# A change to a kernel

A Trainium2 kernel in raw Bass. Each change is traced through the code before it is run; then its result is given, and at the end why.

## The kernel

This version passes the check below. Parts that the changes do not touch are left out, as marked.

~~~python
from contextlib import ExitStack
import concourse.bass as bass
from concourse import mybir
F32 = mybir.dt.float32
BF16 = mybir.dt.bfloat16
F16 = mybir.dt.float16
I32 = mybir.dt.int32
ALU = mybir.AluOpType
ACT = mybir.ActivationFunctionType
AX = mybir.AxisListType
P = 128
CH = 128
# ... lines 13 to 15 left out
WIN = max(WINS)
# ... lines 17 to 21 left out
class Line:
    def __init__(self, eng, sem):
        self.eng, self.sem, self.n, self.off = eng, sem, 0, 0
    def __call__(self, ins):
        ins.then_inc(self.sem, 1)
        self.n += 1
    def sync(self):
        self.eng.wait_ge(self.sem, self.off + self.n)
# ... lines 30 to 38 left out
def build(nc, a, out):
    N, D = a["x"].shape
    E = a["src"].shape[0]
    assert D == P
    PN = divisor(N, P)
    NT = N // PN
    assert NT % 4 == 1 and NT % 5 == 0
    NB = NT // 5
    BT = 5
# ... lines 48 to 51 left out
    QG = divisor(G, P)
    KR = G // QG
    NCH = G * GC
# ... lines 55 to 57 left out
    RESTS = [w - 1 for w in WINS]
# ... lines 59 to 65 left out
    BANKS = 4
    EARLY0, EARLY_PER = 26, 4
    EARLY = (2 * STEPS - EARLY0) * EARLY_PER
    PD = PN + 1
    assert PD <= P and CHECKED > 0 and QS > 1 and NT // 2 + 6 < 4 * QS
    assert max(RESTS) * NT <= 512 and all(w % 2 == 0 for w in KWS) and NT * WIN < 2048
    AW = N + WIN
# ... lines 73 to 78 left out
    LAYERS = a["L2_gnn_W1"].shape[0]
    FW = P + 2
    X0 = P
    LOW = 2048.0
    TOP = 16384.0
    SPANS, j0 = [], 0
    while j0 < NT:
        left = NT - j0
        n = 4 if left > 5 else (left + 1) // 2 if left > 2 else left
        SPANS.append((j0, n))
        j0 += n
    NC = len(SPANS)
    SPANS3, j0 = [], 0
    for _, n in reversed(SPANS):
        SPANS3.append((j0, n))
        j0 += n
    READY = (24, 36, 46)
    WHOLE = EARLY // (2 * NT)
    PART = EARLY % (2 * NT) // 2
# ... lines 98 to 105 stand in the diff
            return ctx.enter_context(nc.sbuf_tensor(name, shape, dt))
        def sem(name):
            return ctx.enter_context(nc.semaphore(name))
        def dram(name, shape, dt):
            return nc.dram_tensor(name, shape, dt).ap()
        RW = KR * GE
        OHW = -(-KWP // 64) * 64
        IOW = sum(KWS[:3]) + P
        SRW = max(RW, HC * P // 2)
        FTW = (STEPS + 1) * 16
        ADJ = sb("ADJ", [P, NT, AW], BF16)
# ... lines 117 to 122 left out
        WB = sb("WB", [P, max(4 * P + 6 * NT, 3 * P + 18 * NT)], F32)
# ... lines 124 to 127 left out
        IDF = sb("IDF", [P, P], F32)
        IDB = sb("IDB", [P, P], BF16)
# ... lines 130 to 133 left out
        SFG = sb("SFG", [P, 4, P], F32)
        SF, SG = SFG[:, 0:2, :], SFG[:, 2:4, :]
        HID = SFG[:, :, :].rearrange("p q n -> p (q n)")
# ... lines 137 to 147 left out
        PS = ctx.enter_context(nc.psum_tensor("PS", [P, 8, 512], F32))
        at = [0]
# ... lines 150 to 178 left out
        ONEB = small(1).bitcast(BF16)[:, 0:1]
# ... lines 180 to 212 left out
        PIECES = [Zf[:, NCH + t * P:NCH + (t + 1) * P] for t in range(12)] + \
# ... lines 214 to 217 left out
        PIECES = [v.bitcast(F16).rearrange("p (q f) -> p q f", q=2) for v in PIECES]
# ... lines 219 to 222 left out
        ZSLOT = [HID[:, k * P:(k + 1) * P] for k in range(4)]
        FD = STW[:, 0:FTW].bitcast(I32)
        FPREV = ADJ[:, NT - 1, 1024:1024 + 2 * FTW].bitcast(I32)
        FDIF = ADJ[:, NT - 2, 1024:1024 + 2 * FTW].bitcast(F32)
        FCUR = ADJ[:, NT - 3, 1024:1024 + 2 * FTW].bitcast(F32)
        assert FTW <= 4 * P and 1024 + 2 * FTW <= XT0
        DT = HPf[:, NT * FW + 4 * P:NT * FW + 6 * P].bitcast(BF16)
        GZ = HPf[:, NT * FW:NT * FW + 5 * P]
        PIECE = BT * PN
        ROWP = HPf[:, NT * FW:NT * FW + PIECE]
        JUNK = HPb[:, 2 * (NT * FW + PIECE):2 * (NT * FW + PIECE) + PIECE]
        ABSW, HOPB = WL1[:, 0, :], WL1[:, 2, :]
        GAT, LOS = (HPf[:, NT * FW + k * 4 * P:NT * FW + (k + 1) * 4 * P] for k in range(2))
# ... lines 236 to 241 stand in the diff
        q1_d = dram("q1_d", [NT, PN, P], F32)
        deg_d, flag_d = dram("deg_d", [NT, N], BF16), dram("flag_d", [NT], F32)
        di_d, s1_d = (dram(n, [N], F32) for n in ("di_d", "s1_d"))
        AG = [PS[:, 0, :], PS[:, 1, :]]
        TP, P1, P2, P3 = (PS[:, b, :] for b in (2, 3, 4, 5))
        RB = [PS[:, 4:6, :].rearrange("p b c -> p (b c)"), PS[:, 6:8, :].rearrange("p b c -> p (b c)")]
        WPS = [PS[:, b, :] for b in range(BANKS)]
        ACC0 = [PS[:, b, 0:n * PN] for b, (_, n) in zip((4, 6, 7, 0, 4, 6, 7), SPANS)]
        CPS = [PS[:, 4, :], PS[:, 5, :]]
        s_in, s_w1, s_w, s_x, s_base, s_const, s_pad, s_rows = (sem("s_" + n) for n in
                                                          ("in", "w1", "w", "x", "base", "const", "pad", "rows"))
        s_dve0, s_dve1, s_act1, s_pool0 = (sem(n) for n in ("s_dve0", "s_dve1", "s_act1", "s_pool0"))
        s_rowt, s_rowc = sem("s_rowt"), sem("s_rowc")
        s_frow, s_fsum = (sem("s_f%d" % k) for k in range(2))
        s_flag, s_flag2 = sem("s_flag"), sem("s_flag2")
        s_oh = sem("s_oh")
        s_ohx = sem("s_ohx")
        s_mv = sem("s_mv")
        s_add = sem("s_add")
        s_bline = sem("s_bline")
        s_goh, s_gox, s_gline, s_glo, s_gpool = (sem("s_g" + n) for n in ("oh", "ox", "line", "lo", "pool"))
        s_lox, s_lom, s_lod, s_loc = (sem("s_lo" + n) for n in "xmdc")
        s_lol = [sem(f"s_lol{k}") for k in range(2)]
        s_adj = sem("s_adj")
        PHASES = {"L0": "zt ez d1 rg d2 z ex dg", "L1a": "d1 rg d2 z", "L1b": "lo tr x", "L2": "d1 rg d2 z",
                  "L3a": "d1 tr z y ht tt he d0 y0", "L3b": "lo y", "L3c": "lo tr x z", "L3d": ""}
        ev = {p: {n: sem(f"{p}_{n}") for n in ("agg red hi hp " + more).split()}
              for p, more in PHASES.items()}
        for n in ("lo", "tr", "x"):
            ev["L3d"][n] = ev["L3c"][n]
        s_ln = [[sem(f"ln{k}_{m}") for m in range((3, 3, 5, 4)[k])] for k in range(4)]
# ... lines 273 to 279 stand in the diff
        s_q1b, s_y0 = sem("s_q1b"), sem("s_y0")
        s_q1, s_q1l = sem("s_q1"), sem("s_q1l")
        s_dout, s_dib, s_inv = sem("s_dout"), sem("s_dib"), sem("s_inv")
        s_dt, s_home = sem("s_dt"), sem("s_home")
        s_first = sem("s_first")
        credited = [s for p in PHASES for n, s in ev[p].items() if not (p == "L3d" and n in ("lo", "tr", "x"))] + [s_y, s_y0, s_q1, s_q1l,
# ... lines 286 to 289 left out
        def bcast(v, n=P):
            return v.rearrange("(o n) -> o n", o=1).broadcast_to([n, v.shape[0]])
# ... lines 292 to 301 left out
        def program(role, e):
# ... lines 303 to 318 left out
            if act:
# ... lines 320 to 323 left out
                e.dma_start(WL1[:, 2], bcast(a["L1_gnn_b2"])).then_inc(s_w, 16)
# ... lines 325 to 327 left out
                e.dma_start(BB[:, :], bcast(a["L0_gnn_b2"])).then_inc(s_w, 16)
                e.dma_start(EPS0, bcast(a["L0_gnn_eps"])).then_inc(s_w, 16)
# ... lines 330 to 338 left out
            if pool:
# ... lines 340 to 355 left out
                line(e.affine_select(out=IDF[:, :], in_=IDF[:, :], compare_op=ALU.not_equal, fill=1.0,
                                     base=0, pattern=[[-1, P]], channel_multiplier=1))
# ... lines 358 to 517 left out
            if pe:
                e.wait_ge(s_const, 2)
                e.wait_ge(s_rows, 1)
                for n, (_, src, bank) in enumerate(tables):
                    s3 = src.rearrange("p (k h e) -> p k h e", k=KR, h=GC)
                    for h in range(GC):
                        if h:
                            e.wait_ge(s_rowc, 2 * n + 1)
                        for k in range(KR):
                            mm = e.transpose(PS[:, bank, k * QG:(k + 1) * QG], s3[0:QG, k, h, :], IDF[0:QG, 0:QG])
# ... lines 528 to 607 left out
        def quick_build(role, e, after):
# ... lines 609 to 739 left out
            if role == "pe":
# ... lines 741 to 743 left out
                def early_sum(k):
# ... lines 745 to 751 left out
                    mm = e.matmul(ACC0[c], PIECES[t][0:PN, q, :], ADJ[0:PN, t, j0 * PN:(j0 + nt) * PN],
# ... lines 753 to 755 left out
                def half(n):
# ... lines 757 to 762 left out
                    for g in range(HG):
# ... lines 764 to 767 left out
                        for c in range(GC):
# ... lines 769 to 771 left out
                            if joined:
                                to = WPS[(group - 1) % BANKS][:, 0:before * NT].rearrange("p (t d) -> p t d", t=NT)
                                mm = e.matmul(to[:, :, bass.ds(places[g], 1)].rearrange("p t o -> p (t o)"), lhs,
# ... lines 775 to 800 left out
            if role == "act":
# ... lines 802 to 804 left out
                def half(n, between, first=0, last=HG):
                    q, h = n // (2 * QS), n % 2
                    vals = [e.snap(r, min_val=0, max_val=N) for r in regs[h]]
                    for g in range(first, last):
# ... lines 809 to 813 left out
                        for part, (t0, t1) in enumerate(((0, NT // 2), (NT // 2, NT))):
                            e.wait_ge(s_mv, moved(group) + part - 1)
                            to = ADJ[0:PD, t0:t1, bass.ds(vals[g] + 1, RESTS[q])]
# ... lines 817 to 845 left out
        def general_build(role, e):
            KV = GW * NT
            ACC = PS[:, 0, 0:KV]
# ... lines 849 to 854 left out
            if role == "dve":
# ... lines 856 to 874 left out
                for w in line.loop(GWN, 3):
# ... lines 876 to 885 left out
                    acc = ACC[0:PD].rearrange("p (d t) -> p t d", t=NT)
# ... lines 887 to 937 left out
        def layers(role, e, general, line):
# ... lines 939 to 954 left out
            if dve:
# ... lines 956 to 963 left out
                def first_diagonal():
                    e.tensor_tensor(diag[:, 0:n], diag[:, 0:n], ones[:, 0:n], ALU.add).then_inc(s_adj, 1)
                e.tensor_tensor(diag[:, n:], diag[:, n:], ones[:, n:], ALU.add).then_inc(s_adj, 1)
                e.tensor_tensor(last, last, IDB[0:PN, 0:PN], ALU.add).then_inc(s_adj, 1)
# ... lines 968 to 979 left out
            def low_part(ph, b, n, z=None):
                done(ev[ph]["hi"], n)
                zb, hi, lo = block(b)
                e.scalar_tensor_tensor(out=lo, in0=hi, scalar=-1.0 if ph in ONE_SUM else -LOW,
                                       in1=zb if z is None else z, op0=ALU.mult, op1=ALU.add)\
                 .then_inc(ev[ph]["hp"], 1)
# ... lines 986 to 990 left out
            def first_of(v, c, spans=SPANS):
                return v[:, 0:spans[c][1] * PN]
            def rows_of(v, c, spans=SPANS):
                n = spans[c][1]
                return v[0:PN, 0:n * P].rearrange("p (t f) -> p t f", f=P)
            def tiles_of(c, spans=SPANS):
                j0, n = spans[c]
                return range(j0, j0 + n)
            def sums(g, c, bank=0):
                return [first_of(PS[:, bank + 2 * (g % 2) + q, :], c) for q in range(2)]
            def each(v, c, spans=SPANS):
                j0, n = spans[c]
                return v[0:PN, j0:j0 + n].rearrange("p (t o) -> p t o", o=1).broadcast_to([PN, n, P])
            def sum_tiles(E_, H, c, accs, turned, group, before, spans=SPANS):
                j0, nt = spans[c]
# ... lines 1006 to 1018 stand in the diff
                        with e.Fori(0, NT) as t:
                            remainder_landed(group, j * NT + t + 1)
                            for q in range(2):
                                mm = e.matmul(accs[q][:, (j - j0) * PN:(j - j0 + 1) * PN],
                                              H[0:PN, bass.ds(t, 1), q, 0:P].rearrange("p o f -> p (o f)"),
                                              LOT[0:PN, 0:PN], start=False, stop=True, skip_group_check=True)
                            mm.then_inc(s_lom, 1)
                    e.wait_ge(s_lom, (group * NT + j0 + nt) * NT + 1)
                    e.sem_inc(E_["agg"], 1)
                else:
                    mm.then_inc(E_["agg"], 1)
            def turn_back(E_, c, off=0):
                done(E_["red"], c + 1)
                done(E_["x"], off + c)
                for m in range(SPANS[c][1]):
                    mm = e.transpose(PS[0:PN, 6, m * P:(m + 1) * P], GAT[:, m * PN:(m + 1) * PN], IDF[:, :])
                mm.then_inc(E_["tr"], 1)
# ... lines 1036 to 1041 left out
            E1, E1b, E2 = ev["L1a"], ev["L1b"], ev["L2"]
            s_stat1, s_sd1, s_rs1 = s_ln[1]
            ZT, HIDP, OUTP, DEGP = (PS[:, b, :] for b in (2, 3, 5, 1))
# ... lines 1045 to 1066 left out
            if sp:
# ... lines 1068 to 1076 left out
                for c, (j0, nt) in enumerate(SPANS):
                    cols = slice(j0 * PN, (j0 + nt) * PN)
                    k = degree_landed(c, 0) - 32
                    if c == 0:
                        parts = ((Zf[:, 4 * P:], 4, 2), (Zf[:, 3 * NCH:], 6, 2))
                        if general:
                            parts = ((Zf, 0, 4),) + parts
# ... lines 1084 to 1086 left out
                    e.dma_start(deg_d[:, cols].rearrange("(o t) d -> o t d", o=1), ADJ[PN:PD, :, cols]).then_inc(s_dt, 16)
                    e.wait_ge(s_dt, k + 16)
                    done(E0["dg"], DG * c)
                    e.dma_start(DT[0:NT, 0:nt * PN], deg_d[:, cols]).then_inc(s_dt, 16)
                    e.wait_ge(s_dt, k + 32)
                    if general:
                        done(E0["dg"], DG * c + 1)
                        e.dma_start(DT[0:NT, 0:nt * PN],
                                    lo_d[PN:PD, :, cols].rearrange("o t d -> (o t) d")).then_inc(s_dt, 16)
# ... lines 1096 to 1219 left out
            if pe:
# ... lines 1221 to 1225 left out
                def outputs0(c, m):
# ... lines 1227 to 1229 left out
                    for k in range(SPANS[c][1]):
                        mm = e.matmul(OUTP[0:PN, k * P:(k + 1) * P], HID[:, k * PN:(k + 1) * PN],
# ... lines 1232 to 1243 left out
                def turned_z(c):
                    done(E0["ez"], c)
                    for k, j in enumerate(tiles_of(c)):
                        for q in range(2):
                            mm = e.matmul(ZT[:, k * PN:(k + 1) * PN], PIECES[j][0:PN, q, :], IDB[0:PN, 0:PN],
                                          start=(q == 0), stop=(q == 1))
                    mm.then_inc(E0["zt"], 1)
                def degrees(c):
                    if c:
                        e.wait_ge(s_stat1, c)
                    for p in range(DG):
                        e.wait_ge(s_dt, degree_landed(c, p))
                        for k, j in enumerate(tiles_of(c)):
                            mm = e.matmul(DEGP[0:PN, j:j + 1], DT[0:NT, k * PN:(k + 1) * PN], ONEB[0:NT], start=(p + k == 0),
# ... lines 1258 to 1263 left out
                for c, (j0, nt) in enumerate(SPANS):
# ... lines 1265 to 1271 left out
                    acc = ACC0[c]
                    for t in range(start, NT):
# ... lines 1274 to 1288 left out
                        for q in range(2):
                            mm = e.matmul(acc, PIECES[t][0:PN, q, :], ADJ[0:PN, t, j0 * PN:(j0 + nt) * PN],
                                          start=(t + q == 0), stop=(t + q == NT), skip_group_check=general or c == WHOLE)
                    if general:
                        for j in range(j0, j0 + nt):
                            for t in range(NT):
                                remainder_landed(0, j * NT + t + 1)
                                for q in range(2):
                                    mm = e.matmul(acc[:, (j - j0) * PN:(j - j0 + 1) * PN], PIECES[t][0:PN, q, :],
# ... lines 1298 to 1300 left out
                        e.sem_inc(E0["agg"], 1)
# ... lines 1302 to 1357 left out
            if pe:
# ... lines 1359 to 1362 left out
                def outputs(c):
                    done(E1["rg"], c + 1)
                    done(E1["z"], c)
                    for m in range(SPANS[c][1]):
                        mm = e.matmul(PS[0:PN, 5, m * P:(m + 1) * P], HID[:, m * PN:(m + 1) * PN], WL1[:, 1],
# ... lines 1368 to 1370 left out
                for c in range(NC):
                    def before(t):
                        if c == 0 and t in first_tile:
                            done(E1["hp"], first_tile[t] + 1)
# ... lines 1375 to 1392 left out
                    acc = sums(c, c)[0]
# ... lines 1394 to 1458 left out
                            done(E1b["hp"], first_tile[t] + 1)
# ... lines 1460 to 1511 left out
            SUMS = WB[:, 3 * P + 6 * NT:3 * P + 11 * NT].rearrange("p (t k) -> p t k", k=NB)
# ... lines 1513 to 1515 left out
            def row_sum(r, t):
                if t == 0:
                    e.wait_ge(s_dout, 33 + 17 * r)
# ... lines 1519 to 1522 left out
                if t == NT - 1:
                    if general:
                        rest_of_row_sums(3 + LAYERS, r)
                    if r < NB - 1:
                        e.sem_inc(s_dout, 1)
# ... lines 1528 to 1574 left out
            def rest_of_row_sums(group, r):
                for j in line.loop(BT, 3 * NT):
                    for t in line.loop(NT, 3):
                        line.sync()
                        remainder_landed(group, (r * BT + j) * NT + t + 1)
                        line(e.tensor_tensor(STW[0:PN, 0:PN], LOT[0:PN, 0:PN], ROWP[0:PN, bass.ds(j * PN, PN)], ALU.mult))
# ... lines 1581 to 1583 left out
                        to = SUMS[0:PN, bass.ds(t, 1), r]
                        line(e.tensor_tensor(to, to, STW[0:PN, PN:PN + 1], ALU.add))
                        line.sync()
                        e.sem_inc(s_lom, 1)
            def close_row_sums():
                line.sync()
                line(e.tensor_reduce(DEG[0:PN], SUMS[0:PN], AX.X, ALU.add))
                line.sync()
# ... lines 1592 to 1597 stand in the diff
                    if isinstance(l, int) and l == 0:
                        e.wait_ge(s_hp2, NC)
                    else:
                        done(E2["hp"], l * NB)
                    settle()
                    for c in range(NC):
                        n = base + c + 1
                        done(E2["d2"], n)
                        e.tensor_scalar(span(Zf, c), first_of(P2, c), bias2(Q_B2, l), None, ALU.add)\
                         .then_inc(E2["z"], 1)
                        done(E2["z"], n)
# ... lines 1609 to 1625 left out
                    if not last:
                        up = RS[:, bass.ds(l, 1)]
                        line(e.tensor_tensor(BNA[:, 0:1], BNA[:, 0:1], up, ALU.mult))
                        line(e.tensor_tensor(BNB[:, 0:1], BNB[:, 0:1], up, ALU.mult))
                        line(e.tensor_copy(CF, SDV[:, bass.ds(l, 1)]))
                        line.sync()
                    e.sem_inc(s_bn["ab"], 1)
                    if last:
                        third_norm()
                    else:
# ... lines 1636 to 1641 stand in the diff
                        done(E2["d1"], n - 1)
                        e.activation(first_of(STW, c), first_of(AG[c % 2], c), ACT.Copy, scale=CF)\
                         .then_inc(E2["red"], 1)
                        done(E2["d1"], n)
                        done(E2["d2"], n - 1)
# ... lines 1647 to 1652 stand in the diff
                    def relu(b):
                        zb = Zf[:, b * BT * PN:(b + 1) * BT * PN]
                        e.activation(zb, zb, ACT.Relu, bias=BNB[:, 0:1], scale=BNA[:, 0:1]).then_inc(s_bn["rel"], 1)
                    relu(0)
                    for b in range(NB):
                        if b + 1 < NB:
# ... lines 1659 to 1661 left out
                        else:
                            e.wait_ge(s_bn["tr"], l * NB + b + 1)
# ... lines 1664 to 1669 left out
            def sum_span(l, c, before):
                if c >= 2:
                    done(E2["red"], l * NC + c - 1)
                acc = first_of(AG[c % 2], c)
# ... lines 1674 to 1688 left out
            def rest_of_layer(l):
                def hidden(c):
                    done(E2["red"], l * NC + c + 1)
                    e.matmul(first_of(P1, c), WB[:, 0:P], first_of(STW, c), start=True, stop=True)\
                     .then_inc(E2["d1"], 1)
                def outputs(c):
                    done(E2["rg"], l * NC + c + 1)
                    done(E2["z"], l * NC + c)
                    e.matmul(first_of(P2, c), WB[:, P:2 * P], first_of(HID, c), start=True, stop=True)\
                     .then_inc(E2["d2"], 1)
# ... lines 1699 to 1715 left out
                e.wait_ge(E2["d2"], (l + 1) * NC + 1)
                e.sem_inc(s_bn["w"], 1)
            def turn_block(l, b, ring=RB):
                e.wait_ge(s_bn["rel"], l * NB + b + 1)
                if b >= 2:
                    done(E2["hp"], l * NB + b - 1)
                for m in range(BT):
                    c = (b * BT + m) * PN
                    mm = e.transpose(ring[b % 2][0:PN, m * P:(m + 1) * P], Zf[:, c:c + PN], IDF[:, :])
                mm.then_inc(s_bn["tr"], 1)
# ... lines 1726 to 1728 left out
            RB3 = [PS[:, 0:2, :].rearrange("p b c -> p (b c)"), PS[:, 2:4, :].rearrange("p b c -> p (b c)")]
            MINE3 = BT - 1
            def third_norm():
                def low(b):
# ... lines 1733 to 1741 left out
                    e.scalar_tensor_tensor(out=HP[0:PN, ts, 1, 0:P], in0=zb, scalar=0.0, in1=HP[0:PN, ts, 0, 0:P],
                                           op0=ALU.max, op1=ALU.subtract).then_inc(E3["hp"], 1)
                for b in range(NB):
                    ts = slice(b * BT, (b + 1) * BT)
                    e.wait_ge(s_bn["tr"], (LAYERS - 1) * NB + b + 1)
# ... lines 1747 to 1749 left out
                    e.sem_inc(E2["hp"], 1)
# ... lines 1751 to 1753 left out
                    for m in range(BT):
                        line(e.bn_aggr(MV[0:PN, b * BT + m, :], LNS[0:PN, b * BT + m, :]))
# ... lines 1756 to 1763 left out
                    line(e.scalar_tensor_tensor(out=NBU[0:PN, ts], in0=MV[0:PN, ts, 0], scalar=-1.0, in1=RSU[0:PN, ts],
                                                op0=ALU.mult, op1=ALU.mult))
                    line.sync()
# ... lines 1767 to 1785 stand in the diff
                    e.activation(HP[0:PN, j, 0, 0:P], tile_of(XR, j), ACT.Relu, bias=NBI[0:PN, j:j + 1],
                                 scale=RS[0:PN, j:j + 1]).then_inc(E3["hi"], 1)
                if b:
                    done(E3["hp"], b)
                for m in range(MINE3):
# ... lines 1791 to 1846 stand in the diff
            if general and dve:
                with e.Fori(0, NT * NT) as m:
                    e.wait_ge(s_lox, m + 1)
# ... lines 1850 to 1852 left out
            VW = HPf[:, 0:9 * P]
            CB = HPf[:, 18 * P:21 * P]
            YT = [HPf[:, 9 * P:12 * P], HPf[:, 12 * P:15 * P], HPf[:, 15 * P:18 * P], HID[:, 0:3 * P]]
            YT = [v.rearrange("p (q n) -> p q n", q=3) for v in YT]
            S3 = [HPf[:, (25 + 3 * k) * P:(28 + 3 * k) * P] for k in range(2)]
            ZS = HPf[:, 21 * P:22 * P]
            L2R = HPf[:, 0:9 * P].rearrange("p (j g n) -> p j g n", j=3, g=3)
# ... lines 1860 to 1899 stand in the diff
                e.dma_start(FB, bcast(a["L3_gnn_fp_b"])).then_inc(s_vw, 16)
                for j in range(3):
                    e.dma_start(L2R[:, j], a["L3_gnn_l2_w"][j].rearrange("(g p) n -> p g n", p=P))\
                     .then_inc(s_vw, 16)
# ... lines 1904 to 1911 stand in the diff
                    if c < NC:
                        row_in(LOS, di_d, c, SPANS)
                    if c == NC - 1:
                        done(s_y0, 16 * NC)
                        e.wait_ge(s_sc[2], 2)
                        for j in range(4):
                            e.dma_start(YT[j][:, :, 0:PN], y_d[:, :, j * PN:(j + 1) * PN].rearrange("q p n -> p q n"))\
                             .then_inc(s_yl[j], 16)
                done(s_y, 16 * 2 * NC)
# ... lines 1921 to 1943 stand in the diff
                    done(E3["y"], n)
                    y_stats(1, k, LOS, SPANS3)
                    done(E3["tr"], n)
                    done(E3b["hi"], n - 1)
                    z = rows_of(HIDN, k, SPANS3)
                    for m, j in enumerate(tiles_of(k, SPANS3)):
                        line(e.scalar_tensor_tensor(out=z[:, m, :], in0=HOPB[0:PN], scalar=DEG[0:PN, j:j + 1],
# ... lines 1951 to 1980 stand in the diff
                        done(E3["red"], n)
# ... lines 1982 to 1996 stand in the diff
                    done(E3["y"], k)
                    done(E3["y0"], k)
                    e.matmul(first_of(PS[:, 1, :], k, SPANS3), WB[:, P:2 * P], first_of(GAT, k, SPANS3), start=True,
                             stop=True).then_inc(E3["d1"], 1)
                def back1(k):
                    done(E3["he"], k)
                    for m in range(SPANS3[k][1]):
                        mm = e.matmul(PS[0:PN, 3, m * P:(m + 1) * P], GAT[:, m * PN:(m + 1) * PN], WB[:, 2 * P:3 * P],
                                      start=True, stop=True)
                    mm.then_inc(E3["tr"], 1)
                def turned_h(k):
                    j0, nt = SPANS3[k]
                    done(E3["z"], k + 1)
                    done(E3["ht"], j0 + nt)
                    for m in range(nt):
                        mm = e.transpose(PS[:, 3, m * PN:(m + 1) * PN], HID[0:PN, m * P:(m + 1) * P], IDF[0:PN, 0:PN])
                    mm.then_inc(E3["tt"], 1)
                def hidden0(k):
                    done(E3["he"], k + 1)
                    done(E3["y"], k + 1)
                    e.matmul(first_of(PS[:, 1, :], k, SPANS3), WB[:, 0:P], first_of(HID, k, SPANS3), start=True,
                             stop=True).then_inc(E3["d0"], 1)
# ... lines 2019 to 2049 stand in the diff
                def weights_turned():
                    done(E3["y0"], NC)
                    done(E3["he"], NC)
                    e.wait_ge(s_vw, 112)
                    for j in range(3):
                        for g in range(3):
                            mm = e.transpose(PS[:, prep[j], g * P:(g + 1) * P], L2R[:, j, g, :], IDF[:, :])
                        mm.then_inc(s_vt, 1)
# ... lines 2058 to 2065 left out
                def weights_bound():
                    e.wait_ge(s_sc[0], 5)
                    for g in range(3):
                        for j in range(2):
                            mm = e.matmul(PS[:, 1, 0:P], BR[:, g * P:(g + 1) * P],
                                          VA[:, (g * 2 + j) * P:(g * 2 + j + 1) * P],
                                          start=(g + j == 0), stop=(g + j == 3))
                    mm.then_inc(s_sc[1], 1)
# ... lines 2074 to 2080 left out
                                done(E3b["hp"], first_tile3[t] + 1)
# ... lines 2082 to 2086 left out
            if act:
                def join(c):
                    done(E3b["agg"], c + 1)
                    done(E3b["y"], c)
                    e.activation(first_of(GAT, c), sums(c, c, 4)[1], ACT.Copy, scale=1 / LOW).then_inc(E3b["lo"], 1)
# ... lines 2092 to 2101 left out
                for j in range(3):
# ... lines 2103 to 2105 left out
                    e.copy(CB[:, j * P:(j + 1) * P], PS[:, prep[j], 3 * P:4 * P]).then_inc(s_vv, 1)
                for c in range(3, NC):
                    join(c)
                e.wait_ge(s_bn["var"], LAYERS + 1)
                e.activation(SDV[:, 0:3], MV[:, 0:3, 1], ACT.Sqrt, bias=EPSC).then_inc(s_bn["sd"], 1)
                e.wait_ge(s_bn["ab"], LAYERS + 1)
            if dve:
                def joined(c):
                    n = c + 1
                    done(E3b["lo"], n)
                    e.tensor_tensor(first_of(GAT, c), sums(c, c, 4)[0], first_of(GAT, c), ALU.add).then_inc(E3b["red"], 1)
                    e.wait_ge(s_dib, dib0 + 32 * NC + 16 * n)
# ... lines 2118 to 2179 left out
            if sp:
                def store(j, k, n, more=True):
                    if more:
                        done(s_vq, n)
                        e.dma_start(YT[k][:, :, 0:PN],
                                    y_d[:, :, bass.ds((j + 4) * PN, PN)].rearrange("q p n -> p q n"))\
                         .then_inc(s_yl[k], 16)
                    e.wait_ge(s_vd, n + 2)
                    e.dma_start(q1_d[bass.ds(j, 1)].rearrange("o p f -> (o p) f"), S3[k % 2][0:PN, P:2 * P])\
                     .then_inc((s_q1, s_q1b)[k % 2], 16)
# ... lines 2190 to 2221 left out
            if pe:
# ... lines 2223 to 2225 left out
                def post(j, k, n):
                    e.wait_ge(s_vr, n * 3 + 1)
                    e.wait_ge(s_vd, n)
                    for q in range(3):
                        mm = e.matmul(PS[0:PN, 4 + k % 2, 0:3 * P], YT[k][:, q, 0:PN], VW[:, q * 3 * P:(q + 1) * 3 * P],
# ... lines 2231 to 2278 left out
                    e.tensor_tensor(first_of(GAT, c), sums(c, c)[0], first_of(LOS, c), ALU.add).then_inc(Ec["red"], 1)
# ... lines 2280 to 2341 left out
                            done(Ed["hp"], first_tile[t] + 1)
# ... lines 2343 to 2387 left out
~~~

## The check

Each version is built for the chip and then run in the instruction-level simulator with its race detector on. The run must end, and the outputs must be finite and agree with the reference within bounds. A version can fail by a data race, a semaphore race, a deadlock, NaN or inf, wrong values, a read of memory that it has not written, or a refusal by the build. The simulator fills memory that was never written with NaN and refuses most reads of bytes that still belong to an earlier tile. The race detector takes semaphore waits and drains, with what follows from them, as order. Queue order serves between TensorE's matmuls and transposes, except in the row-tile case below; on another engine it does not order a compute instruction's write after an earlier compute instruction's read, whatever the distance. It also counts as data races, when nothing orders them, two engines on one PSUM bank and 32-partition quadrant, reads included; two matmuls from different row tiles of one tiling mode into one bank and quadrant; and two Pool instructions in which different Q7 cores both read or both write the same 16 partitions, the cores being counted from each operand's start partition. A wait on an engine's compute instruction covers its earlier compute instructions. Most reads of SBUF or PSUM bytes last written under another tensor's name are refused, padding included.

## Change 1, to the kernel above

~~~diff
--- before.py
+++ after.py
@@ -98,8 +98,15 @@
     assert WHOLE == 2 and EARLY % 2 == 0 and SPANS[2][1] == 4
     assert all(2 * NT * c // EARLY_PER + EARLY0 > h for c, h in enumerate(READY))
     GROUPS = 6
-    TURN = ((0, 8, "act"), (8, 8, "dve"), (16, 8, "act"), (24, 1, "dve"))
-    assert NT == 25
+    NP = -(-N // 16) * 16
+    KEPT = PN // 16 * 16
+    assert NT * NP <= NT * AW and KEPT < PN
+    TURNED, s0 = [], 0
+    for j0, n in SPANS3:
+        s1 = -(-(j0 + n) * PN // 16) * 16
+        TURNED.append((s0, s1))
+        s0 = s1
+    assert s0 == NP
     ctx = ExitStack()
     with ctx:
         def sb(name, shape, dt):
@@ -236,6 +243,8 @@
         HB = Zf[:, 0:NT * P].bitcast(F16).rearrange("p (t q f) -> p t q f", t=NT, q=2)
         XIN = HPf[:, 0:NT * P].rearrange("p (t f) -> p t f", t=NT)
         IOC = XRf[:, RW:RW + HC * P // 2].bitcast(F16).rearrange("p (n c) -> p n c", c=HC)
+        ADJT = ADJ[:, :, :].rearrange("p t d -> p (t d)")[:, 0:NT * NP].rearrange("p (t s) -> p t s", t=NT)
+        adj_d = dram("adj_d", [NP, NT, P], BF16)
         base_d = dram("base_d", [G + 2], I32)
         lo_d = dram("lo_d", [P, NT, AW], BF16)
         y_d = dram("y_d", [3, P, N], F32)
@@ -273,7 +282,7 @@
         s_soft, s_sc = sem("s_soft"), [sem(f"s_sc{m}") for m in range(3)]
         s_bn = {n: sem("bn_" + n) for n in ("var", "sd", "ab", "rel", "tr", "w")}
         s_wt = sem("s_wt")
-        s_at = {n: sem("at_" + n) for n in ("tr", "act", "dve")}
+        s_kept, s_turned = sem("s_kept"), [sem(f"s_turned{k}") for k in range(2)]
         s_y, s_yl0, s_vw, s_vt, s_vc, s_vm, s_vv, s_vr, s_vq, s_vd = (sem("s_v%d" % k) for k in range(10))
         s_yl = [s_yl0] + [sem(f"s_yl{k}") for k in range(1, 4)]
         s_null, s_xg = sem("s_null"), sem("s_xg")
@@ -1006,13 +1015,12 @@
                 for t in range(NT):
                     before(t)
                     if turned:
-                        cols = ADJ[0:PN, j0:j0 + nt, t * PN:(t + 1) * PN]
+                        cols = ADJT[0:PN, t, j0 * PN:(j0 + nt) * PN]
                     else:
                         cols = ADJ[0:PN, t, j0 * PN:(j0 + nt) * PN]
                     for q in range(2):
                         two = accs[0] is not accs[1]
-                        to = accs[q].rearrange("p (j d) -> p j d", d=PN) if turned else accs[q]
-                        mm = e.matmul(to, H[0:PN, t, q, 0:P], cols, start=(t == 0 and (two or q == 0)),
+                        mm = e.matmul(accs[q], H[0:PN, t, q, 0:P], cols, start=(t == 0 and (two or q == 0)),
                                       stop=(t == NT - 1 and (two or q == 1)), skip_group_check=general)
                 if general:
                     for j in range(j0, j0 + nt):
@@ -1592,6 +1600,12 @@
                 line(e.tensor_tensor(DEG[0:PN], DEG[0:PN], DI[0:PN], ALU.mult))
                 line.sync()
                 e.sem_inc(s_dout, 1)
+            def columns(t, p0, p1):
+                v = ADJ[p0:p1, t, 0:P]
+                return bass.AP(v.tensor, v.offset, [v.ap[0], [PN, NT], [1, P]])
+            def keep(t):
+                for p0, p1 in ((0, KEPT), (KEPT, PN)):
+                    e.dma_start(adj_d[t * PN + p0:t * PN + p1], columns(t, p0, p1)).then_inc(s_kept, 16)
             def layer2(l, last):
                 base = l * NC
                 if dve:
@@ -1636,6 +1650,9 @@
                         for b in range(NB):
                             low_part("L2", b, l * NB + b + 1, turned_block(b))
                 if act:
+                    if l == 0:
+                        e.wait_ge(s_adj, 3)
+                        e.dma_start(adj_d[N:NP], columns(0, 0, NP - N)).then_inc(s_kept, 16)
                     for c in range(NC):
                         n = base + c + 1
                         done(E2["agg"], n)
@@ -1647,6 +1664,8 @@
                         settle()
                         e.activation(first_of(HID, c), first_of(P1, c), ACT.Relu, bias=bias2(Q_B1, l))\
                          .then_inc(E2["rg"], 1)
+                        if base + c < NT:
+                            keep(base + c)
                     e.wait_ge(s_bn["var"], l + 1)
                     e.activation(BNS, BNM[:, 1:2], ACT.Sqrt, bias=EPSC).then_inc(s_bn["sd"], 1)
                     e.wait_ge(s_bn["ab"], l + 1)
@@ -1767,19 +1786,11 @@
                     line(e.tensor_tensor(NBI[0:PN, ts], NBU[0:PN, ts], DIL[0:PN, ts], ALU.mult))
                     line.sync()
                     e.sem_inc(s_rs3, 1)
-                    if b == 1:
-                        copy_row(0)
-                    if b == 3:
-                        copy_row(1)
                 low(NB - 1)
             def third_high(b):
                 ts = slice(b * BT, (b + 1) * BT)
                 e.wait_ge(s_stat3, b + 1)
                 e.activation(SDV[0:PN, ts], MV[0:PN, ts, 1], ACT.Sqrt, bias=EPSC[0:PN]).then_inc(s_sd3, 1)
-                if b == 1:
-                    copy_row(0)
-                if b == 3:
-                    copy_row(1)
                 e.wait_ge(s_rs3, b + 1)
                 for m in range(BT):
                     j = b * BT + m
@@ -1791,56 +1802,16 @@
                     j = b * BT + m
                     e.activation(GZ[0:PN, m * P:(m + 1) * P], tile_of(XR, j), ACT.Relu, bias=NBI[0:PN, j:j + 1],
                                  scale=RS[0:PN, j:j + 1]).then_inc(s_z3, 1)
-            def turned_in(part):
-                b0, n, _ = TURN[part]
-                q = 4 + 2 * (part % 2)
-                if n < 4:
-                    return PS[0:PN, q, 0:n * PN]
-                return PS[0:PN, q:q + n // 4, 0:4 * PN]
-            def turn_part(r, part):
-                b0, n, who = TURN[part]
-                if r or part >= 2:
-                    e.wait_ge(s_at[who], r * 2 + part // 2)
-                for m in range(n):
-                    b = b0 + m
-                    mm = e.matmul(PS[:, 4 + 2 * (part % 2) + m // 4, m % 4 * PN:(m % 4 + 1) * PN],
-                                  ADJ[0:PN, r, b * PN:b * PN + P], IDB[0:PN, 0:PN], start=True, stop=True)
-                mm.then_inc(s_at["tr"], 1)
-            def copy_row(r):
-                for part in ((1, 3) if dve else (0, 2)):
-                    b0, n, who = TURN[part]
-                    e.wait_ge(s_at["tr"], r * 4 + part + 1)
-                    to = ADJ[0:PN, r, b0 * PN:(b0 + n) * PN]
-                    if n > 4:
-                        to = to.rearrange("p (q d) -> p q d", d=4 * PN)
-                    (e.tensor_copy if dve else e.copy)(to, turned_in(part)).then_inc(s_at[who], 1)
             if pe:
                 sum_span(0, 0, first_span)
-            if dve or pe:
-                for l in range(LAYERS - 1):
-                    layer2(l, False)
-            elif act:
-                with e.Fori(0, LAYERS - 1) as l:
-                    layer2(l, False)
-            layer2(LAYERS - 1, True)
+            for l in range(LAYERS):
+                layer2(l, l == LAYERS - 1)
             if pe:
-                turn_block(LAYERS - 1, 0, RB3)
-                turn_block(LAYERS - 1, 1, RB3)
-                turn_part(0, 0)
-                turn_part(0, 1)
-                turn_block(LAYERS - 1, 2, RB3)
-                turn_part(0, 2)
-                turn_part(0, 3)
-                turn_block(LAYERS - 1, 3, RB3)
-                turn_part(1, 0)
-                turn_part(1, 1)
-                turn_block(LAYERS - 1, 4, RB3)
-                turn_part(1, 2)
-                turn_part(1, 3)
+                for b in range(NB):
+                    turn_block(LAYERS - 1, b, RB3)
             bank4 = PS[:, 4, :].bitcast(BF16)
             if general and pe:
-                e.wait_ge(s_at["act"], 4)
-                e.wait_ge(s_at["dve"], 4)
+                done(E2["hp"], LAYERS * NB)
                 with e.Fori(0, NT * NT) as m:
                     e.wait_ge(s_lod, m * 32 + 16)
                     e.transpose(bank4[0:PN, 0:PN], LOX[0:PN, 0:PN], IDB[0:PN, 0:PN]).then_inc(s_lox, 1)
@@ -1860,40 +1831,34 @@
             L2T = HPf[:, 9 * P:18 * P].rearrange("p (j g n) -> p j g n", j=3, g=3)
             BBR, FP, FB = HPf[:, 18 * P:21 * P], HPf[:, 21 * P:24 * P], HPf[:, 24 * P:25 * P]
             VA, BR, CA = HPf[:, 9 * P:15 * P], HPf[:, 15 * P:18 * P], HPf[:, 21 * P:23 * P]
+            def sums3(c):
+                return first_of(PS[:, (4, 5, 6, 7, 2, 0, 2)[c], :], c, SPANS3)
             first_tile3 = {j0: c for c, (j0, n) in enumerate(SPANS3)}
             wt0 = 32 * LAYERS
             dib0 = 16 * NC
-            def window_rows(c):
-                return tiles_of(c + 1, SPANS3) if c + 1 < NC else ()
+            def store(q, c, tile, spans, sem):
+                j0, nt = spans[c]
+                e.dma_start(y_d[q][:, j0 * PN:(j0 + nt) * PN], first_of(tile, c, spans)).then_inc(sem, 16)
+            def row_in(tile, v, c, spans):
+                j0, nt = spans[c]
+                e.dma_start(first_of(tile, c, spans), bcast(v[j0 * PN:(j0 + nt) * PN])).then_inc(s_dib, 16)
             if sp:
+                def turned(c):
+                    if c >= 2:
+                        e.wait_ge(s_turned[c % 2], c // 2 * 16)
+                    s0, s1 = TURNED[c]
+                    e.dma_start(ADJT[:, :, s0:s1], adj_d[s0:s1].rearrange("s t d -> s (t d)"), transpose=True)\
+                     .then_inc(s_turned[c % 2], 16)
+                e.wait_ge(s_dout, 118)
+                e.wait_ge(s_kept, 16 * (2 * NT + 1))
+                done(E2["agg"], NC * LAYERS)
+                turned(0)
+                turned(1)
                 done(E2["d2"], NC * LAYERS)
-                e.wait_ge(s_dout, 118)
                 e.dma_start(WB[:, 0:2 * P].rearrange("p (q n) -> p q n", q=2),
                             a["L3_gnn_l1_w"][0:2].rearrange("q p n -> p q n")).then_inc(s_wt, 16)
-                def store(q, c, tile, spans, sem):
-                    j0, nt = spans[c]
-                    e.dma_start(y_d[q][:, j0 * PN:(j0 + nt) * PN], first_of(tile, c, spans)).then_inc(sem, 16)
-                def row_in(tile, v, c, spans):
-                    j0, nt = spans[c]
-                    e.dma_start(first_of(tile, c, spans), bcast(v[j0 * PN:(j0 + nt) * PN])).then_inc(s_dib, 16)
-                for c in range(NC + 1):
-                    if c:
-                        done(E3["y"], c)
-                        store(1, c - 1, LOS, SPANS3, s_y)
-                    if c == NC:
-                        break
-                    if c == 0:
-                        done(E3["hp"], NB)
-                    else:
-                        done(E3["tr"], c)
-                        done(E3["d1"], c)
-                    row_in(GAT, di_d, c, SPANS3)
-                    done(s_y, 16 * c)
-                    done(E3["z"], c)
-                    row_in(LOS, s1_d, c, SPANS3)
-                    if c:
-                        done(E3["y0"], c)
-                        store(0, c - 1, HID, SPANS3, s_y0)
+                for c in range(2, NC):
+                    turned(c)
                 done(E3["agg"], NC)
                 e.dma_start(FP.rearrange("p (j n) -> p j n", j=3),
                             a["L3_gnn_fp_w"].rearrange("(j p) n -> p j n", p=P)).then_inc(s_vw, 16)
@@ -1904,8 +1869,6 @@
                 done(s_y, 16 * NC)
                 done(E3["z"], NC)
                 row_in(LOS, di_d, 0, SPANS)
-                done(E3["y0"], NC)
-                store(0, NC - 1, HID, SPANS3, s_y0)
                 for c in range(1, NC + 1):
                     done(E3b["y"], c)
                     store(2, c - 1, STW, SPANS, s_y)
@@ -1921,23 +1884,13 @@
             def y_stats(q, c, tile, spans):
                 line(e.bn_stats(STATS[:, q, c, :], first_of(tile, c, spans)))
             if dve:
-                for c in range(NC + 1):
-                    rows = list(window_rows(c))
-                    k = c - 1
+                for k in range(NC):
                     n = k + 1
-                    def row():
-                        if rows:
-                            copy_row(rows.pop(0))
-                    if c == 0:
-                        while rows:
-                            row()
-                        continue
                     w = lambda v: first_of(v, k, SPANS3)
                     done(E3["agg"], n)
                     e.wait_ge(s_dib, dib0 + 32 * n)
-                    e.scalar_tensor_tensor(out=w(GAT), in0=w(PS[:, 2 - 2 * (k % 2), :]), scalar=1 / LOW, in1=w(GAT),
+                    e.scalar_tensor_tensor(out=w(GAT), in0=sums3(k), scalar=1 / LOW, in1=w(GAT),
                                            op0=ALU.mult, op1=ALU.mult).then_inc(E3["red"], 1)
-                    row()
                     done(E3["d1"], n)
                     e.scalar_tensor_tensor(out=w(LOS), in0=w(LOS), scalar=B_L3[:, R_B1, 1:2], in1=w(PS[:, 1, :]),
                                            op0=ALU.mult, op1=ALU.add).then_inc(E3["y"], 1)
@@ -1951,30 +1904,20 @@
                                                     in1=PS[0:PN, 3, m * P:(m + 1) * P], op0=ALU.mult, op1=ALU.add))
                     line.sync()
                     e.tensor_tensor(z, z, each(DIL, k, SPANS3), ALU.mult).then_inc(E3["z"], 1)
-                    row()
                     j0, nt = SPANS3[k]
                     done(E3b["hi"], n)
                     e.scalar_tensor_tensor(out=HB[0:PN, j0:j0 + nt, 1, :], in0=HB[0:PN, j0:j0 + nt, 0, :], scalar=-LOW,
                                            in1=z, op0=ALU.mult, op1=ALU.add).then_inc(E3b["hp"], 1)
-                    row()
                     done(E3["d0"], n)
                     e.tensor_scalar(w(HID), w(PS[:, 1, :]), B_L3[:, R_B1, 0:1], None, ALU.add).then_inc(E3["y0"], 1)
                     done(E3["y0"], n)
                     y_stats(0, k, HID, SPANS3)
-                    while rows:
-                        row()
             if act:
-                for c in range(NC + 1):
-                    rows = list(window_rows(c))
-                    k = c - 1
+                done(E3["hp"], NB)
+                row_in(GAT, di_d, 0, SPANS3)
+                row_in(LOS, s1_d, 0, SPANS3)
+                for k in range(NC):
                     n = k + 1
-                    def row():
-                        if rows:
-                            copy_row(rows.pop(0))
-                    if c == 0:
-                        while rows:
-                            row()
-                        continue
                     j0, nt = SPANS3[k]
                     done(s_y0, 16 * k)
                     if k:
@@ -1982,15 +1925,22 @@
                     for m, j in enumerate(tiles_of(k, SPANS3)):
                         e.activation(HID[0:PN, m * P:(m + 1) * P], tile_of(XR, j), ACT.Relu, bias=NBU[0:PN, j:j + 1],
                                      scale=RSU[0:PN, j:j + 1]).then_inc(E3["ht"], 1)
-                    row()
+                    done(E3["y"], n)
+                    store(1, k, LOS, SPANS3, s_y)
+                    if n < NC:
+                        done(E3["tr"], n)
+                        done(E3["d1"], n)
+                        row_in(GAT, di_d, n, SPANS3)
                     done(E3["z"], n)
                     e.activation(HB[0:PN, j0:j0 + nt, 0, :], rows_of(HIDN, k, SPANS3), ACT.Copy, scale=1 / LOW)\
                      .then_inc(E3b["hi"], 1)
-                    row()
                     done(E3["tt"], n)
                     e.copy(first_of(HID, k, SPANS3), first_of(PS[:, 3, :], k, SPANS3)).then_inc(E3["he"], 1)
-                    while rows:
-                        row()
+                    if n < NC:
+                        done(s_y, 16 * n)
+                        row_in(LOS, s1_d, n, SPANS3)
+                    done(E3["y0"], n)
+                    store(0, k, HID, SPANS3, s_y0)
             if pe:
                 def hidden1(k):
                     done(E3["red"], k + 1)
@@ -2019,31 +1969,17 @@
                 hooks = {4: hidden1, 6: back1, 12: turned_h, 17: hidden0}
                 e.wait_ge(s_wt, wt0 + 16)
                 for c in range(NC):
-                    parts = [(r, q) for r in window_rows(c) for q in range(4)]
-                    at = {}
-                    for i, part in enumerate(parts):
-                        at.setdefault(1 + i * 24 // len(parts), []).append(part)
                     def before(t):
-                        if c == 0:
-                            if t == 0:
-                                done(E2["hp"], (LAYERS - 1) * NB + 4)
-                                e.wait_ge(s_at["act"], 2 * SPANS3[0][1])
-                                e.wait_ge(s_at["dve"], 2 * SPANS3[0][1])
-                            if t % BT == 0:
-                                done(E3["hp"], t // BT + 1)
+                        if c == 0 and t % BT == 0:
+                            done(E3["hp"], t // BT + 1)
+                        if c == 1 and t == 0:
+                            done(E2["hp"], LAYERS * NB)
                         if c and t in hooks:
                             hooks[t](c - 1)
-                        for part in at.get(t, ()):
-                            turn_part(*part)
-                    if c:
-                        j1 = sum(SPANS3[c])
-                        e.wait_ge(s_at["act"], 2 * j1)
-                        e.wait_ge(s_at["dve"], 2 * j1)
-                    if c == 1:
-                        done(E2["hp"], LAYERS * NB)
-                    if c >= 2:
-                        done(E3["red"], c - 1)
-                    acc = first_of(PS[:, 2 - 2 * (c % 2), :], c, SPANS3)
+                    e.wait_ge(s_turned[c % 2], (c // 2 + 1) * 16)
+                    if c == 6:
+                        done(E3["red"], 5)
+                    acc = sums3(c)
                     sum_tiles(E3, HP, c, (acc, acc), True, 4 + LAYERS, before, SPANS3)
             prep = (2, 3, 1)
             if pe:
~~~

### Trace

1. The diff in order.
 - Constants: `TURN` goes. `NP`, `KEPT` and `TURNED` arrive, along with their asserts.
 - Buffers: `ADJT` is a view of ADJ, and `adj_d` is a DRAM tensor [NP, NT, P] in bf16.
 - Semaphores: `s_at` (three) is replaced by `s_kept` and `s_turned[0..1]`.
 - `sum_tiles`: turned columns come from ADJT and the output is 2-D.
 - `columns`/`keep`: ADJ is copied to `adj_d` from the Activation queue in layer 2.
 - `copy_row` and `turn_part` go. Activation's layer loop is unrolled.
 - `general and pe`: waits on E2 hp replace waits on `s_at`.
 - `sums3`: banks (4,5,6,7,2,0,2).
 - SP: seven transposing DMAs. `row_in` and the y stores of L3a move from SP to Activation.
 - DVE and Activation L3a loops lose the row copies. PE waits on `s_turned`.

2. Sizes. NT = 25. SPANS has lengths 4,4,4,4,4,3,2, so NC = 7, and SPANS3 has 2,3,4,4,4,4,4. PN is not printed; PN = 100 serves as an example, giving N = 2500, NP = 2512, KEPT = 96. TURNED ends at 208, 512, 912, 1312, 1712, 2112, 2512. Every width is a multiple of 16 and every start a multiple of 32 bytes; the row pitch of 5024 bytes is 157·32. The Trainium skill's DMA page asks for a 2-byte dtype, an SBUF destination, a partition dim in 16s, 32-byte alignment and an HWDGE queue, and all of these hold. All transposes come from SP, so there is one stream.

3. Is the transposed content right? `columns(t,p0,p1)` reads A[t·PN+p, j·PN+i] for j < 25, i < 128, into `adj_d[s, j, i]`. The transpose gives ADJT[i, j, s] = A[s, j·PN+i]. The old turned ADJ held, at [d, j, t·PN+p], the entry A[j·PN+p, t·PN+d]. The new `ADJT[0:PN, t, j0*PN:...]` yields the same operand. Columns up to 24·PN+128 were already read by the removed `ADJ[0:PN, r, b*PN:b*PN+P]`, so those bytes are written. Content agrees.

4. Is `adj_d` full before it is read? Activation emits one pad DMA (12 rows in the example) and two per tile for base+c = 0..24, which is 51 DMAs or 816 increments. SP waits `16*(2*NT+1)` = 816. The pad DMA follows `e.wait_ge(s_adj, 3)`, and the three diagonal adds give three. The 25 keeps need 7·LAYERS ≥ 25; LAYERS is not printed. The count matches.

5. ADJT overwrites ADJ: who still reads ADJ at turned(0)? Keeps are covered by s_kept, layer-2 sums by `done(E2["agg"], NC * LAYERS)`, and row sums on DVE by `e.wait_ge(s_dout, 118)`. In-flight transposes write disjoint columns. Closed.

6. Semaphores of the transposes: even c wait 16, 32, 48, 64 on `s_turned[0]`; odd c wait 16, 32, 48 on `s_turned[1]`. SP issues c ≥ 2 only after the previous transpose of that parity. Span c = 1 reads columns 200..499; 200..207 come from turned(0), which PE awaited at c = 0. No intermediate count is met by two DMAs.

7. PSUM. c = 0 writes bank 4 while DVE may read RB3 in banks 0–3: disjoint. P2 in bank 4 was drained before `rel`, for which `turn_block` waits. c = 1 waits for all E2 hp before t = 0, so hooks in banks 1 and 3 are safe, as are c = 4 (bank 2) and c = 5 (bank 0). c = 6 reuses bank 2 after `done(E3["red"], 5)`, which is c = 4's reduction. `prep` uses bank 2 after y0 of all seven, later than red 7. In the general branch bank 4 also takes the remainder transposes, and DVE's last read there meets sums3(0); its ordering lines are left out and the branch may not run.

8. The moved L3a DMAs: is there a cycle? At k = 0 Activation does ht, y 1, store, tr 1 and d1 1, GAT load, z 1, hi, tt 1, he, LOS load, y0, store. PE's hidden1(0) needs red; back1(0) needs he 0; turned_h needs z and ht; hidden0 needs he 1. DVE's red at k = 1 needs both loads, both issued before Activation waits for red 2. No cycle. GAT is reloaded after its PE readers; LOS after its store and after z, which follows y_stats. `s_dib` reaches dib0+32n only with both loads of step n, since the next GAT load waits for tr n.

9. Who wrote the DRAM rows those loads read, and does the new issuer know it? In the old code SP ran `e.wait_ge(s_dout, 118)` before `row_in(GAT, di_d, ...)` and `row_in(LOS, s1_d, ...)`. The new Activation code runs only `done(E3["hp"], NB)` and then both loads. The 118 wait stays on SP, in front of the transposes.

10. What do the counts of s_dout say? Row r starts at 33+17r, so r = 4 starts at 101. `close_row_sums` forms DEG·DI and adds 1, giving 102. The remaining 16 to reach 118 is a DMA completion, consistent with the store of that result to `s1_d`. The storing line is left out.

11. di_d: DVE waited for 33 and more in `row_sum` before E3 hp, so a completed di_d store reaches Activation through that increment. s1_d: DVE's own increment comes before the store, so E3 hp cannot by itself imply that the store landed. The Trainium skill's DMA page says a DMA reading what an earlier DMA wrote needs the first one's completion semaphore; queue order is no substitute.

12. Could another path carry 118 to Activation? SP passes 118 to turned(0), then PE through `s_turned[0]`, then E3 agg, DVE red and y. Activation reaches those waits (`done(E3["y"], n)`) only after the k = 0 loads are issued. The E3 hp chain runs through DVE's third_norm and Activation's own work, and no printed line there waits on s_dout at 118. `s_wt` reaches PE from the weight loads, but the printed SP wait for 118 sits after the layers. Only an unseen wait would close it.

13. Weighing. The transpose, banks and counters close. The first fault met is Activation's k = 0 `row_in(LOS, s1_d, 0, SPANS3)`: the row sums probably finished long before, so values would be right, yet nothing printed orders that read after the s1_d store. Forecast: a DRAM data race, with some doubt for left-out waits.

Verdict before the run: it fails with a data race (chance of passing: 42 in 100).

### Result

The version failed with a data race.

~~~text
RaceCondition: Single-core race (core 0)
READ(s1_d) without proper synchronization with prior op WRITE(s1_d) that updates s_dout to 118, but this READ only waited on s_dout >= 101. Both are SDMA packets (numbered per (queue, engine) ring, over the whole run, in the order their producers registered them): prior is packets on HWDGE queue of SP (qSPDynamicHW) engines 0,1,2,3,4 (#70 on engine 0); current is packets on HWDGE queue of Activation (qActDynamicHW) engines 0,1,2,3,4,5,6,7,8,9,10,11,12,13,14,15 (#69 on engine 0): different DMA queues, and nothing but a waited semaphore orders packets across queues. Remedy: wait the earlier DMA' [cut]
Prior Instruction I-219 :  SP DMACopy wait:S[s_dout]>=102 out=[dt.float32@s1_d_set:[[1, 125], [125, 25], [1, 1]]] in=[dt.float32@SM_set+25:[[303, 125], [1, 25], [1, 1]]] queue=qSPDynamicHW mode=Copy oob_is_err=True cce_op=AluOpType.bypass single_packet=False ant_dge_precooked=True  update:S[s_dout]+=16
Current Instruction I-9726 : ACT DMACopy out=[dt.float32@HPb_set+3762:[[4274, 128], [1, 250]]] in=[dt.float32@s1_d_set:[[0, 128], [1, 250]]] queue=qActDynamicHW mode=Copy oob_is_err=True cce_op=AluOpType.bypass single_packet=False ant_dge_precooked=True  update:S[s_dib]+=16
~~~

## Trying a fix

Steps 9 to 13 found it: I-219 is SP's s1_d store, which waits for 102 and raises `s_dout` to 118; I-9726 is Activation's k = 0 LOS load, ordered only by 101. Activation needs the 118 wait itself; its later s1_d loads then follow.

~~~diff
--- before.py
+++ after.py
@@ -1916,4 +1916,5 @@
                 done(E3["hp"], NB)
                 row_in(GAT, di_d, 0, SPANS3)
+                e.wait_ge(s_dout, 118)
                 row_in(LOS, s1_d, 0, SPANS3)
                 for k in range(NC):
~~~

The wait counts the full completion of the s1_d store before Activation issues its first read; the reads of later spans come after it in Activation's program. SP already waits for the same 118 and needs no L3a load for it, so a cycle is unlikely. The remaining doubt is a second fault behind this one: PSUM bank reuse, the transposes, or the 25 keeps, which need enough layers. Chance of passing: 72 in 100.

The patched version passed the check.

The run confirms that the wait closes the reported race, that nothing deadlocks and that the outputs agree in the simulator; the patched version was not run on a chip. It cures the fault and takes back nothing of the change: the wait is for the store's own completion count, and the di_d load into GAT stays ahead of it. All it gives up is issuing the s1_d load, and what follows it in Activation's program, before that store has landed.

## Why change 1 failed

The deciding rule is in the Trainium skill's DMA page: a DMA that reads what an earlier DMA wrote must wait for the first one's completion semaphore, and neither queue nor engine is a substitute. On that page a chip is exposed too; whether stale bytes would be read at this timing is not run.

Before the change SP issued these loads itself, after its own `e.wait_ge(s_dout, 118)`, and that wait protected them.

The trace in hindsight. Steps 9 to 11 decided it, and they hold: the moved loads, the wait left on SP, and the counts. The message confirms the s1_d store, whose line was left out and which step 10 inferred. Step 12 left open an unseen wait; the message shows none that orders the load after the store. Step 11's view that di_d was covered is supported by the patched version, which waits only after the GAT load and passes.

PN was only an example in step 2; the message gives 125, so N = 3125, NP = 3136 and KEPT = 112, and the pad DMA of step 4 has 11 rows. The simulator's pass of the patched version found no fault in the transposes, banks and counters of steps 2 to 8; it does not show whether the general branch in step 7, which rested on left-out lines, ran.

To carry over. When a DMA load moves to another issuing engine, list each wait that preceded it on the old engine and check that the full completion count of the store that wrote its source is still waited for ahead of the load, by the new engine itself or, as for di_d here, by another engine whose later increment the new engine waits for.
